# A change to a kernel

A Trainium2 kernel in raw Bass. Each change is traced through the code before it is run; then its result is given, and at the end why.

## The inputs

The reference program's inputs, by name, type and shape:

~~~text
L0_attn_x: float32 [8, 1024, 512]
L0_attn_time_decay: float32 [512]
L0_attn_time_first: float32 [512]
L0_attn_time_mix_k: float32 [1, 1, 512]
L0_attn_time_mix_v: float32 [1, 1, 512]
L0_attn_time_mix_r: float32 [1, 1, 512]
L0_attn_Wk: float32 [512, 512]
L0_attn_Wv: float32 [512, 512]
L0_attn_Wr: float32 [512, 512]
L0_attn_Wo: float32 [512, 512]
L0_ffn_scores: float32 [2048, 8]
L0_ffn_expert_weights: float32 [2048, 2]
L0_ffn_top_experts: int32 [2048, 2]
L0_ffn_w1: float32 [512, 4096]
L0_ffn_w2: float32 [4096, 512]
L0_c: float32 [8, 512]
L0_wmod: float32 [512, 3072]
~~~

## The kernel

This version passes the check below. Parts that the changes do not touch are left out, as marked.

~~~python
import math
from contextlib import ExitStack
import concourse.bass as bass
from concourse import mybir
P = 128
F32 = mybir.dt.float32
F32R = mybir.dt.float32r
ALU = mybir.AluOpType
ACT = mybir.ActivationFunctionType
EPS = 1e-5
LN_EXP_SET = 6
NEG_HUGE = -1e38
GATE_FLOOR = 0.25
# ... lines 14 to 16 left out
B, T, C = 8, 1024, 512
CT = C // P
ST = 512
TT_ = ST // P
STEPS = B * T // ST
# ... lines 22 to 31 left out
MK, MV, MR, MO = range(4)
SPLIT = 3
SCALE1, SHIFT1, SCALE2, SHIFT2 = range(4)
def network(nc, io, per, scratch, out):
    with ExitStack() as ctx:
        def sb(name, shape, dt=F32):
            return ctx.enter_context(nc.sbuf_tensor(name, shape, dt))
        def sem(name):
            return ctx.enter_context(nc.semaphore(name))
# ... lines 41 to 47 left out
        yT = sb("yT", [P, 2, CT, ST])
        wT_at = nc.sbuf_base
        per["wT"] = sb("wT", [P, 4 - SPLIT, CT, C])
# ... lines 51 to 58 left out
        num = sb("num", [P, 2, 2, ST])
        gw = sb("out_weight", [P, 2, 2, ST])
        state_bufs = sb("state_bufs", [P, 2, 2, ST])
        e1, ha = state_bufs[:, 0], state_bufs[:, 1]
        per["siluT"] = sb("siluT", [P, CT, B])
# ... lines 64 to 76 left out
        mix_hi = sb("mix_hi", [P, SPLIT, CT, ST], F32R)
        whole_at = nc.sbuf_base
        whole = sb("whole", [P, SPLIT, CT, ST])
        mix_lo = nc.alloc_sbuf_tensor_at("mix_lo", [P, SPLIT, CT, ST], F32R, offset=whole_at)
        mix = [whole[:, 0], whole[:, 1], whole[:, 2]]
        w_at = nc.sbuf_base
        per["wT_hi"] = sb("wT_hi", [P, SPLIT, CT, C], F32R)
        per["wT_lo"] = sb("wT_lo", [P, SPLIT, CT, C], F32R)
# ... lines 85 to 94 left out
        HALF = CT // 2
        def at(name, shape, offset, dt=F32):
            return nc.alloc_sbuf_tensor_at(name, shape, dt, offset=offset)
        KB = 1024
        def x_raw(name, dt):
            first = at(name + "0", [P, 5, HALF, ST], w_at + 28 * KB, dt)
            late = at(name + "0_late", [P, 2, HALF, ST], hT_at, dt)
            second = at(name + "1", [P, 7, HALF, ST], state_at, dt)
            return ([first[:, i] for i in range(5)] + [late[:, i] for i in range(2)], [second[:, i] for i in range(7)])
        xq, xq_lo = x_raw("xq", F32), x_raw("xq_lo", F32R)
        xq_hi = [at(f"xq_hi{p}", [P, 7, HALF, ST], (w_at, state_at + 28 * KB)[p], F32R) for p in range(PAIRS)]
        x1 = at("x1", [P, TT_, C], w_at + 28 * KB)
        w2_last_hi = at("w2_last_hi", [P, FT, C], w_at + 36 * KB, F32R)
        w2_last_lo = at("w2_last_lo", [P, FT, C], w_at + 40 * KB, F32R)
        f_gate = at("ffn_gate", [P, PAIRS, C], w_at + 44 * KB)
        w1_at = (xin_at, whole_at)
        w1q = [at(f"w1q{q}", [P, 8, HALF, P], w1_at[q]) for q in range(2)]
        w1q_lo = [at(f"w1q_lo{q}", [P, 8, HALF, P], w1_at[q], F32R) for q in range(2)]
        w1q_hi = [at(f"w1q_hi{q}", [P, 7, HALF, P], w1_at[q] + 8 * KB, F32R) for q in range(2)]
        w2raw = at("w2raw", [P, FT, C], whole_at + 15 * KB)
        w2_hi = at("w2_hi", [P, FT, C], whole_at + 19 * KB, F32R)
        w2_lo = [at("w2_lo_first", [P, C], gate_at, F32R), w2_lo_second]
        y_rest = at("y_rest", [P, TOKT - TT_, C], mix_at)
        y = [y_first[:, t] for t in range(TT_)] + [y_rest[:, t] for t in range(TOKT - TT_)]
        h_at, h_hi_at = (yT_at, wT_at), (yT_at + 8 * KB, xres_at)
        hq = [at(f"hq{q}", [P, FT, 2, ST], h_at[q]) for q in range(2)]
        hq_lo = [at(f"hq_lo{q}", [P, FT, 2, ST], h_at[q], F32R) for q in range(2)]
        hq_hi = [at(f"hq_hi{q}", [P, FT, 2, ST], h_hi_at[q], F32R) for q in range(2)]
        proj = [ctx.enter_context(nc.psum_tensor(f"proj{m}", [P, 2, ST], F32)) for m in range(3)]
        misc = ctx.enter_context(nc.psum_tensor("misc", [P, 2, ST], F32))
        up = [proj[0][:, 0], proj[0][:, 1], proj[1][:, 0], proj[1][:, 1]]
        down = [proj[2][:, 0], proj[2][:, 1], misc[:, 0], misc[:, 1]]
        def xT_bank(c, k):
# ... lines 128 to 134 stand in the diff
        gate_rows, gate_abs = xres[0:B, 0:2, :], xres[0:B, 2:4, :]
        pair1 = state[:, 1].rearrange("p a i t -> p (a i t)")
        wmod_ga = pair1[:, 506:506 + CT * C].rearrange("p (k n) -> p k n", k=CT)
        silu_exp, silu_den, silu_rec = (
            pair1[:, i * CT * B:(i + 1) * CT * B].rearrange("p (c b) -> p c b", c=CT) for i in range(3))
        siluT = per["siluT"]
        chan_ps = misc[:, 0, 0:5 * CT]
        cT_ps = misc[:, 1, 0:CT * B].rearrange("p (k b) -> p k b", k=CT)
        wmod2 = xin[:].rearrange("p h t c -> p (h t) c").rearrange("p (k q) c -> p k q c", k=CT)
        mod2_ps = misc[:, 0, 0:2 * CT * B].rearrange("p (q c b) -> p q c b", q=2, c=CT)
        mod1_ps = proj[1][:, 0, 0:2 * CT * B].rearrange("p (q c b) -> p q c b", q=2, c=CT)
        c_loaded = sem("c_loaded")
        chan_loaded = sem("chan_loaded")
        w_loaded = [sem(f"w_loaded{m}") for m in range(4)]
        wmod1_loaded = sem("wmod1_loaded")
        wmod_ga_loaded = sem("wmod_ga_loaded")
        wmod_gb_loaded = sem("wmod_gb_loaded")
        ident_zero = sem("ident_zero")
        ident_ready = sem("ident_ready")
        eps_ready = sem("eps_ready")
        chan_in_psum = sem("chan_in_psum")
        chan_ready = sem("chan_ready")
# ... lines 157 to 165 left out
        gates_in_psum = sem("gates_in_psum")
        gates_taken = sem("gates_taken")
# ... lines 168 to 175 left out
        wt_lo_ready = sem("wt_lo_ready")
        wo_in_psum = sem("wo_in_psum")
        wt_even = sem("wt_even")
        wt_odd = sem("wt_odd")
# ... lines 180 to 192 left out
        hT_ready = sem("hT_ready")
# ... lines 194 to 218 left out
        inv_ready = sem("inv_ready")
        num_added = sem("num_added")
        y_ready = sem("y_ready")
# ... lines 222 to 282 left out
        def over_batches(eng, batch):
            batch(0, first=True, last=False)
            with eng.Fori(1, B - 1) as b:
                batch(b, first=False, last=False)
            batch(B - 1, first=False, last=True)
# ... lines 288 to 293 left out
        def _(sp):
            def load_w1(g, q, static):
                at = slice(g, g + 1) if static else bass.ds(g, 1)
                for i, first in ((0, A11), (1, A21)):
                    sp.dma_start(w1q[q][:, first:first + 2].rearrange("p j k f -> p (j k) f"),
# ... lines 299 to 309 left out
            def load_gate(b):
                sp.dma_start(gate[:], scratch["gates"][0, bass.ds(b, 1), :].to_broadcast([P, C])
# ... lines 312 to 318 left out
            for i, name in enumerate(("mix_k", "mix_v", "mix_r", "decay", "first")):
# ... lines 320 to 323 left out
            for m, name in enumerate(("Wk", "Wv", "Wr", "Wo")):
                sp.dma_start(w_raw[m], io[name].rearrange("(t p) c -> p t c", p=P)).then_inc(w_loaded[m], 16)
# ... lines 326 to 330 left out
            def batch(b, first, left):
                for h in range(2):
                    s = b * 2 + h
                    if first and h == 1:
                        sp.wait_ge(gate_rows_ready, 1)
                        sp.dma_start(scratch["gates"].rearrange("g b c -> b g c"), gate_rows).then_inc(gates_stored, 16)
                        sp.wait_ge(gates_stored, 16)
                        load_gate(b)
                    if not first and h == 1:
# ... lines 340 to 348 left out
                    if not (first and h == 0 or left == 0 and h == 1):
                        residual(s - 1, 1 - h, not first)
# ... lines 351 to 359 left out
            with sp.Fori(1, B - 2) as b:
                batch(b, False, 2)
            batch(B - 2, False, 1)
            batch(B - 1, False, 0)
# ... lines 364 to 384 left out
            for b in range(PAIRS):
                sp.dma_start(f_gate[:, b], per["gates"][1, b:b + 1, :].to_broadcast([P, C])).then_inc(gates_loaded, 16)
# ... lines 387 to 392 left out
        def _(pool):
# ... lines 394 to 401 left out
            def add_states(u, p, q, old):
# ... lines 403 to 407 left out
                pool.dma_start(num[:, q], st[:, 1, :, 0:ST], accum_op=ALU.add).then_inc(num_added, 16)
# ... lines 409 to 428 left out
            pool.wait_ge(x_copied[1], B * 16)
# ... lines 430 to 439 left out
        def _(act):
# ... lines 441 to 466 left out
            def x_leading(p, slot):
# ... lines 468 to 478 left out
                nc.scalar.activation(xq_hi[p][:, slot], xq[p][source], ACT.Copy).then_inc(xhi_ready, 1)
            def w1_leading(g, q, old):
# ... lines 481 to 483 left out
                for a, z in ((A22, S1), (S1, S4 + 1)):
                    nc.scalar.activation(w1q_hi[q][:, a - 1:z - 1], w1q[q][:, a:z], ACT.Copy).then_inc(w1hi_ready, 1)
            def w2_leading(g, dest):
                act.wait_ge(w2_loaded, g * 16 + 16)
                for f in range(FT):
                    nc.scalar.activation(dest[:, f], w2raw[:, f], ACT.Copy).then_inc(w2hi_ready, 1)
            def take_p1(n, q, old):
                if old:
                    act.wait_ge(y_in_psum, n * 8 - 8)
                else:
                    act.wait_ge(o_in_psum, STEPS * 4 - 4)
                act.wait_ge(p1_in_psum, n + 1)
                nc.scalar.activation(hq[q][:, 0, 0], up[0], ACT.Copy).then_inc(p1_taken, 1)
            def gelu(n, q, which, new_q0=False, new_q1=False):
                act.wait_ge((c22_ready, c11_ready, c12_ready, c21_ready)[which], n + 1)
                i, l = ORDER[which]
                nc.scalar.activation(hq[q][:, i, l], hq[q][:, i, l], ACT.Gelu_apprx_tanh).then_inc(gelu_ready, 1)
                act.wait_ge(gelu_ready, n * 4 + which + 1)
                if new_q0:
                    act.wait_ge(o_in_psum, STEPS * 4)
                if new_q1:
                    for half in range(2):
                        act.wait_ge(out_stored[half], STEPS * 16 + 16)
                nc.scalar.activation(hq_hi[q][:, i, l], hq[q][:, i, l], ACT.Copy).then_inc(hhi_ready, 1)
            def transposed_weights(m, cs):
                for c in cs:
                    act.wait_ge(wt_in_psum, 4 * m + c + 1)
# ... lines 511 to 517 stand in the diff
                act.wait_ge(lnv_ready, s + 1)
                nc.scalar.activation(rstd[:], lnv[:], ACT.Exp, scale=-0.5).then_inc(rstd_ready, 1)
            def normalise(s, h):
                act.wait_ge(nmr_ready, s + 1)
                for t in range(TT_):
                    nc.scalar.activation(xin[:, h, t], xin[:, h, t], ACT.Identity, bias=nmr[:, t:t + 1],
                                         scale=rstd[:, t:t + 1]).then_inc(xn_ready, 1)
            def modulate(s, b, cs, first_step):
                act.wait_ge(mod_ready, b + 1)
                act.wait_ge(shift_ready, s + 1)
                if not first_step:
                    act.wait_ge(mixsum_ready, s * 8)
                    act.wait_ge(shiftprod_ready, s * 4)
                for c in cs:
                    act.wait_ge(xnT_in_psum, s * 4 + c + 1)
                    nc.scalar.activation(hT[:, c, 1:ST + 1], misc[:, c % 2], ACT.Identity,
                                         bias=mod[:, SHIFT1, c:c + 1], scale=mod[:, SCALE1, c:c + 1]
                                         ).then_inc(hT_ready, 1)
            def mixprods(s, m, cs, old):
                if old:
                    act.wait_ge(in_psum[m], s * 2)
                for c in cs:
                    if m == 0:
                        act.wait_ge(hT_ready, s * 4 + c + 1)
                    nc.scalar.activation(mix[m][:, c], hT[:, c, 1:ST + 1], ACT.Copy,
                                         scale=per["chan"][:, m, c:c + 1]).then_inc(mixprod_ready, 1)
            def shifted_products(s, old):
                if old:
                    act.wait_ge(in_psum[2], s * 2)
                for k in range(0, CT, 2):
                    if old:
                        act.wait_ge(mix_added[k // 2], s * 16)
                    for c in range(k, k + 2):
                        nc.scalar.activation(mix[2][:, c], hT[:, c, 1:ST + 1], ACT.Copy,
                                             scale=per["chan"][:, 2, c:c + 1]).then_inc(mixprod_ready, 1)
                    for c in range(k, k + 2):
                        nc.scalar.activation(y_first[:, c], hT[:, c, 0:ST], ACT.Copy,
                                             scale=per["one_less_mix"][:, 2, c:c + 1]).then_inc(shiftprod_ready, 1)
            def mix_leading(s, m, by_dma=False):
                for k in range(0, CT, 2):
                    if by_dma:
                        act.wait_ge(mix_added[k // 2], s * 16 + 16)
                    else:
                        act.wait_ge(mixsum_ready, s * 8 + 4 * m + k + 2)
                    nc.scalar.activation(mix_hi[:, m, k:k + 2], mix[m][:, k:k + 2], ACT.Copy).then_inc(mixhi_ready, 1)
            def evacuate_r(u, old):
# ... lines 564 to 566 left out
                nc.scalar.activation(er, proj[2][:], ACT.Relu, bias=per["r_floor"][:, 0:1]).then_inc(r_taken, 1)
# ... lines 568 to 581 left out
            def output_weight(u, p, q, old):
                if old:
                    act.wait_ge(y_ready, u - 1)
                for i in range(2):
                    c = 2 * p + i
                    nc.scalar.activation(gw[:, q, i], kp[:, i], ACT.Relu, bias=per["cap_less_u"][:, c:c + 1],
                                         scale=-1.0).then_inc(gw_arg, 1)
                act.wait_ge(gw_arg, u * 2 + 2)
                nc.scalar.activation(gw[:, q], gw[:, q], ACT.Exp, bias=per["log_cap"][:, 0:1], scale=-1.0
                                     ).then_inc(gw_ready, 1)
            def log_den(u, q):
                act.wait_ge(full_den_ready, u + 1)
                nc.scalar.activation(gw[:, q], gw[:, q], ACT.Ln, scale=LOG_SCALE).then_inc(log_ready, 1)
            def inverse(u, q):
                act.wait_ge(log_ready, u + 1)
                nc.scalar.activation(gw[:, q], gw[:, q], ACT.Exp, bias=per["log_shift"][:, 0:1], scale=-1.0
                                     ).then_inc(inv_ready, 1)
            act.add_instruction(mybir.InstLoadActFuncSet(name=nc.get_next_instruction_name(),
                                                         act_func_set_id=LN_EXP_SET, ins=[], outs=[]))
            act.wait_ge(cT_in_psum, 1)
            nc.scalar.activation(silu_exp[:], cT_ps, ACT.Exp, scale=-1.0).then_inc(c_exp_ready, 1)
            act.wait_ge(chan_ready, 1)
            nc.scalar.activation(per["neg_w"][:], per["chan"][:, 3, :], ACT.Exp).then_inc(decay_ready, 1)
            act.wait_ge(eps_ready, 4)
            rstd_of(0)
            normalise(0, 0)
            transposed_weights(0, range(0, 2))
            act.wait_ge(mod_rows_in_psum, 1)
            nc.scalar.activation(mod_rows[:, 0], proj[1][0:B, 0], ACT.Copy).then_inc(mod_rows_ready, 1)
            modulate(0, 0, range(CT), True)
            mixprods(0, 0, range(CT), False)
            transposed_weights(1, range(0, 2))
            mix_leading(0, 0)
            mixprods(0, 1, range(CT), False)
            transposed_weights(1, range(2, 3))
            mix_leading(0, 1)
            transposed_weights(1, range(3, 4))
            act.wait_ge(const_ready, 3)
# ... lines 620 to 632 stand in the diff
                    u = b * 4 + 2 * h
                    ahead = not (last and h == 1)
                    nb = b + h
                    behind = not (first and h == 0)
                    if ahead:
                        modulate(s + 1, nb, range(CT), False)
                        mixprods(s + 1, 0, range(CT), True)
                    if last and h == 1:
                        chunk_modulate(0, range(0, 2))
                    evacuate_r(u, behind)
                    if ahead:
                        mix_leading(s + 1, 0)
                    log_den(u, 0)
                    inverse(u, 0)
                    if last and h == 1:
# ... lines 648 to 653 stand in the diff
                        w1_leading(0, 0, False)
                    if ahead:
                        mixprods(s + 1, 1, range(CT), True)
                    if not last:
                        rstd_of(s + 2)
                    elif h == 0:
                        chunk_rstd(0)
                        chunk_normalise(0)
                    if not last:
                        shifted_products(s + 1, True)
                    evacuate_r(u + 1, True)
                    if ahead:
                        mix_leading(s + 1, 1)
                    log_den(u + 1, 1)
                    inverse(u + 1, 1)
                    if not last:
                        normalise(s + 2, h)
                    if ahead:
                        if last:
                            mixprods(s + 1, 2, range(CT), True)
                        if not last:
                            mix_leading(s + 1, 2, True)
                        state_weights(u + 2, 0)
                        if last:
                            mix_leading(s + 1, 2)
# ... lines 679 to 710 left out
            def turn(it, first, last):
                for j in range(4):
                    n, q = it * 4 + j, j % 2
                    if first and j < 2:
# ... lines 715 to 728 left out
        def _(pe):
# ... lines 730 to 818 left out
            def transposes(s, h, cs, old):
                pe.wait_ge(xn_ready, s * 4 + 4)
                for c in cs:
                    if c >= 2:
                        pe.wait_ge(hT_ready, s * 4 + c - 1)
                    elif old:
                        pe.wait_ge(res_ready, s * 4 - 8)
                    for t in range(TT_):
                        last = nc.tensor.transpose(misc[:, c % 2, t * P:(t + 1) * P], xin[:, h, t, c * P:(c + 1) * P],
                                                   per["ident"][:])
                    last.then_inc(xnT_in_psum, 1)
            def project(s, h, p, u, ms, old):
                for m in ms:
                    if m < SPLIT:
                        pe.wait_ge(mixlo_ready, s * 2 * SPLIT + 2 * m + 2)
# ... lines 834 to 839 left out
                    for i in range(2):
                        d = 2 * p + i
                        for c in range(CT):
                            if m < SPLIT:
                                hi, lo = (per[w][:, m, c, d * P:(d + 1) * P] for w in ("wT_hi", "wT_lo"))
                                nc.tensor.matmul(proj[m][:, i], hi, mix_hi[:, m, c], start=(c == 0), stop=False)
                                nc.tensor.matmul(proj[m][:, i], hi, mix_lo[:, m, c], start=False, stop=False)
                                last = nc.tensor.matmul(proj[m][:, i], lo, mix_hi[:, m, c], start=False,
                                                        stop=(c == CT - 1))
                            else:
                                last = nc.tensor.matmul(proj[m][:, i], per["wT"][:, m - SPLIT, c, d * P:(d + 1) * P],
                                                        mix[m][:, c], start=(c == 0), stop=(c == CT - 1))
                    last.then_inc(in_psum[m], 1)
            def out_project(s, b, h, ts, ahead):
                pe.wait_ge(y_ready, s * 2 + 2)
                for t in ts:
                    if t >= 2:
                        pe.wait_ge(res_ready, s * 4 + t - 1)
                    elif ahead:
                        pe.wait_ge(hT_ready, s * 4 + 8 + t + 3)
                    else:
                        pe.wait_ge(res_ready, s * 4 - 1 + t)
                        pe.wait_ge(xT_ready, 4)
                    for c in range(CT):
                        last = nc.tensor.matmul(misc[:, t % 2], yT[:, h, c, t * P:(t + 1) * P],
                                                per["wT"][:, MO - SPLIT, c],
                                                start=(c == 0), stop=(c == CT - 1))
                    last.then_inc(o_in_psum, 1)
            def transpose_weights(m, cs=range(CT)):
                pe.wait_ge(w_loaded[m], 16)
                for c in cs:
                    before = 4 * m + c - 2
                    if before >= 0:
                        pe.wait_ge(wt_lo_ready, before + 1)
                    for t in range(CT):
# ... lines 875 to 889 stand in the diff
                for k in range(CT):
                    last = nc.tensor.matmul(dest, siluT[:, k, :], w[:, k, col * C:(col + 1) * C], start=(k == 0),
                                            stop=(k == CT - 1))
                return last
            def second_modulation():
                pe.wait_ge(wmod2_loaded, 16)
                pe.wait_ge(res_ready, STEPS * 4 - 9)
                for q in range(2):
                    for c in range(CT):
                        for k in range(CT):
                            last = nc.tensor.matmul(mod2_ps[:, q, c, :], wmod2[:, k, 1 - q, c * P:(c + 1) * P],
                                                    siluT[:, k, :], start=(k == 0), stop=(k == CT - 1))
                last.then_inc(mod2_in_psum, 1)
            def gates(g):
                pe.wait_ge(hT_ready, 3 + g)
                pe.wait_ge((wmod_ga_loaded, wmod_gb_loaded)[g], 16)
                modulation(misc[0:B, g], (wmod_ga, wmod_gb)[g], 0).then_inc(gates_in_psum, 1)
            pe.wait_ge(ident_ready, 1)
            pe.wait_ge(chan_loaded, 80)
            nc.tensor.transpose(chan_ps, chan_rows, per["ident"][0:5 * CT, 0:5 * CT]).then_inc(chan_in_psum, 1)
            pe.wait_ge(c_loaded, 16)
            for k in range(CT):
                last = nc.tensor.transpose(cT_ps[:, k, :], c_in[:, k * P:(k + 1) * P], per["ident"][0:B, 0:B])
# ... lines 913 to 915 left out
            modulation(proj[1][0:B, SCALE1], wmod1, 1).then_inc(mod_rows_in_psum, 1)
            transpose_weights(MK, range(0, 2))
            modulation(proj[1][0:B, SHIFT1], wmod1, 0).then_inc(mod_rows_in_psum, 1)
            pe.wait_ge(chan_ready, 1)
            transposes(0, 0, range(0, 2), False)
            pe.wait_ge(mod_rows_ready, 2)
            for q in range(2):
                for c in range(CT):
                    last = nc.tensor.transpose(mod1_ps[:, q, c, :], mod_rows[:, q, c * P:(c + 1) * P],
                                               per["ident"][0:B, 0:B])
            last.then_inc(mod1_in_psum, 1)
            transpose_weights(MK, range(2, 3))
            transposes(0, 0, range(2, 3), False)
            transpose_weights(MK, range(3, 4))
            transposes(0, 0, range(3, 4), False)
            transpose_weights(MV, range(0, 2))
            gates(0)
            transpose_weights(MV, range(2, 3))
            pe.wait_ge(wt_lo_ready, 4)
            project(0, 0, 0, 0, range(0, 1), False)
            transpose_weights(MV, range(3, 4))
            transpose_weights(MR, range(0, 2))
            pe.wait_ge(mod1_ready, 2)
            pe.wait_ge(wt_lo_ready, 8)
# ... lines 940 to 952 stand in the diff
                for h in range(2):
                    s = b * 2 + h
                    u = b * 4 + 2 * h
                    ahead = not (last and h == 1)
                    behind = not (first and h == 0)
                    project(s, h, 1, u + 1, range(1, 2), True)
                    if last and h == 1:
                        chunk_transposes(0, range(3, 4))
# ... lines 961 to 966 stand in the diff
                        out_project(s - 1, b - 1 + h, 1 - h, range(2, 4), ahead)
# ... lines 968 to 973 stand in the diff
                        chunk_transposes(0, range(0, 1))
                    if ahead:
                        project(s + 1, 1 - h, 1, u + 3, range(0, 1), True)
                    if not last:
                        transposes(s + 2, h, range(2, 4), True)
                    elif h == 0:
                        chunk_transposes(0, range(1, 2))
                    if ahead:
                        project(s + 1, 1 - h, 0, u + 2, range(2, 3), True)
                    if last and h == 0:
                        chunk_transposes(0, range(2, 3))
            over_batches(pe, batch)
            chunk_transposes(1, range(CT))
            out_project(STEPS - 1, B - 1, 1, range(0, 2), False)
            first_p1(0, 0, 0, 0, False, True)
            first_p2(0, 0, 0, True)
            first_p6(0, 0, 0, False, True)
            first_p5(0, 0, 0, False, True)
            out_project(STEPS - 1, B - 1, 1, range(2, 4), False)
            first_p7(0, 0, 0, False, True)
            chunk_transposes(2, range(CT))
            first_p34(0, 0, 0, True)
# ... lines 996 to 1003 left out
            def turn(it, first, last):
                for j in range(4):
# ... lines 1006 to 1010 left out
                    old, new_x = not (first and j == 0), first and j < 2
# ... lines 1012 to 1024 left out
        def _(dve):
# ... lines 1026 to 1052 left out
            def chunk_neg_mean_rstd(c):
# ... lines 1054 to 1056 left out
                nc.vector.scalar_tensor_tensor(out=f_nmr[:, ts], in0=f_mv[:, ts, 0], scalar=-1.0, in1=f_rstd[:, ts],
                                               op0=ALU.mult, op1=ALU.mult).then_inc(f_nmr_ready, 1)
            def chunk_normalise(c):
                dve.wait_ge(f_nmr_ready, c + 1)
                for t in range(4 * c, 4 * c + 4):
                    nc.vector.tensor_scalar(y[t], y[t], f_rstd[:, t:t + 1], f_nmr[:, t:t + 1], ALU.mult, ALU.add
# ... lines 1063 to 1115 left out
            def scale(n, p, t):
                dve.wait_ge(f_y_ready, n * 8 + t + 1)
                tile = p * 8 + t
                nc.vector.scalar_tensor_tensor(out=y[tile], in0=y[tile], scalar=wsum[:, tile:tile + 1],
                                               in1=f_gate[:, p], op0=ALU.mult, op1=ALU.mult).then_inc(scaled_ready, 1)
            def early_finish(t):
                tile = LATE + t
                dve.wait_ge(f_y_ready, (QUADS - 2) * 8 + TT_ + t + 1)
                nc.vector.scalar_tensor_tensor(out=y[tile], in0=y[tile], scalar=wsum[:, tile:tile + 1],
                                               in1=f_gate[:, 1], op0=ALU.mult, op1=ALU.mult).then_inc(early_scaled, 1)
# ... lines 1126 to 1129 left out
            def last_finish(t):
                tile = LATE + t
                dve.wait_ge(y_in_psum, QUADS * 8 - TT_ + t + 1)
                nc.vector.scalar_tensor_tensor(out=x1[:, t], in0=down[t], scalar=wsum[:, tile:tile + 1],
                                               in1=f_gate[:, 1], op0=ALU.mult, op1=ALU.mult).then_inc(last_scaled, 1)
# ... lines 1135 to 1146 left out
            def neg_mean_rstd(s, old):
# ... lines 1148 to 1151 left out
                nc.vector.scalar_tensor_tensor(out=nmr[:], in0=mv[:, :, 0], scalar=-1.0, in1=rstd[:],
                                               op0=ALU.mult, op1=ALU.mult).then_inc(nmr_ready, 1)
            def shift(s, h, first_step):
# ... lines 1155 to 1159 left out
                else:
                    dve.wait_ge(hT_ready, s * 4)
                    nc.vector.tensor_copy(hT[:, :, 0], hT[:, :, ST]).then_inc(shift_ready, 1)
            def batch_mod(b, wait_free):
                if wait_free:
                    dve.wait_ge(hT_ready, b * 8)
                nc.vector.tensor_copy(mod[:], per["modT"][:, bass.ds(b, 1), 0:2, :].rearrange("p o q c -> p (o q) c")
                                      ).then_inc(mod_ready, 1)
            def add_shifted(s, m, cs):
                for c in cs:
# ... lines 1170 to 1172 left out
                    nc.vector.scalar_tensor_tensor(out=mix[m][:, c], in0=hT[:, c, 0:ST],
                                                   scalar=per["one_less_mix"][:, m, c:c + 1], in1=mix[m][:, c],
                                                   op0=ALU.mult, op1=ALU.add).then_inc(mixsum_ready, 1)
            def mix_rest(s, m, ks):
                for k in ks:
                    dve.wait_ge(mixhi_ready, s * 2 * SPLIT + 2 * m + k // 2 + 1)
                    nc.vector.tensor_tensor(mix_lo[:, m, k:k + 2], mix[m][:, k:k + 2], mix_hi[:, m, k:k + 2],
                                            ALU.subtract).then_inc(mixlo_ready, 1)
# ... lines 1181 to 1188 left out
            def running_max(u, p):
# ... lines 1190 to 1192 left out
                for i in range(2):
                    c = 2 * p + i
                    nc.vector.tensor_tensor_scan(st[:, 0, i, 1:ST + 1], per["w"][:, c:c + 1].to_broadcast([P, ST]),
                                                 proj[0][:, i], st[:, 0, i, 0:1], ALU.add, ALU.max
                                                 ).then_inc(max_ready, 1)
                dve.wait_ge(max_ready, u * 2 + 2)
                nc.vector.tensor_tensor(kp[:], proj[0][:], st[:, 0, :, 0:ST], ALU.subtract).then_inc(kp_ready, 1)
            def denominator_states(u, p):
# ... lines 1201 to 1203 left out
                for i in range(2):
                    nc.vector.tensor_tensor_scan(st[:, 2, i, 1:ST + 1], e1[:, i], ha[:, i], st[:, 2, i, 0:1],
                                                 ALU.mult, ALU.add).then_inc(den_state, 1)
            def weighted_values(u, q):
                dve.wait_ge(in_psum[1], u + 1)
                dve.wait_ge(den_state, u * 2 + 2)
                nc.vector.tensor_tensor(ha[:], ha[:], proj[1][:], ALU.mult).then_inc(e2v_ready, 1)
                dve.wait_ge(gw_ready, u + 1)
                nc.vector.tensor_tensor(num[:, q], gw[:, q], proj[1][:], ALU.mult).then_inc(n2_ready, 1)
            def numerator_states(u, p):
                st = state[:, p]
                dve.wait_ge(e2v_ready, u + 1)
                for i in range(2):
                    nc.vector.tensor_tensor_scan(st[:, 1, i, 1:ST + 1], e1[:, i], ha[:, i], st[:, 1, i, 0:1],
                                                 ALU.mult, ALU.add).then_inc(num_state, 1)
            def denominator(u, p, q):
                dve.wait_ge(n2_ready, u + 1)
                nc.vector.tensor_tensor(gw[:, q], gw[:, q], state[:, p, 2, :, 0:ST], ALU.add).then_inc(den_ready, 1)
            def full_denominator(u, q):
                dve.wait_ge(er_ready, u + 1)
                dve.wait_ge(den_ready, u + 1)
                nc.vector.scalar_tensor_tensor(out=gw[:, q], in0=er, scalar=1.0, in1=gw[:, q], op0=ALU.add,
                                               op1=ALU.mult).then_inc(full_den_ready, 1)
            def output(u, p, q, h, s, wait_free):
                if wait_free:
                    dve.wait_ge(o_in_psum, s * 4 - 4)
                dve.wait_ge(num_added, u * 16 + 16)
                dve.wait_ge(inv_ready, u + 1)
                nc.vector.tensor_tensor(yT[:, h, 2 * p:2 * p + 2], num[:, q], gw[:, q], ALU.mult).then_inc(y_ready, 1)
            def residual(step, b, ts, old):
                dve.wait_ge(gate_loaded, b * 16 + 16)
                for t in ts:
                    dve.wait_ge(o_in_psum, step * 4 + t + 1)
                    if old and t % 2 == 0:
                        dve.wait_ge(out_stored[t // 2], step * 16)
                    nc.vector.tensor_tensor(xres[:, t], misc[:, t % 2], gate[:], ALU.mult).then_inc(res_ready, 1)
            def low_weights(m, cs, both=False):
                for c in cs:
                    if both:
                        dve.wait_ge(wt_in_psum, 4 * m + c + 1)
                        nc.vector.tensor_copy(per["wT_hi"][:, m, c, :], proj[2][:, c % 2]).then_inc(wt_hi_copied, 1)
                        dve.wait_ge(wt_hi_copied, c - 1)
                    else:
                        dve.wait_ge(wt_hi_ready, 4 * m + c + 1 - (2 if m else 0))
                    nc.vector.tensor_tensor(per["wT_lo"][:, m, c, :], proj[2][:, c % 2], per["wT_hi"][:, m, c, :],
# ... lines 1249 to 1255 stand in the diff
                                            1.0 - q, None, ALU.add).then_inc(done, 1)
            dve.wait_ge(chan_in_psum, 1)
            nc.vector.tensor_copy(per["chan"][:].rearrange("p i c -> p (i c)"), chan_ps).then_inc(chan_ready, 1)
            dve.wait_ge(c_exp_ready, 1)
            nc.vector.tensor_scalar(silu_den[:], silu_exp[:], 1.0, None, ALU.add).then_inc(silu_step, 1)
            dve.wait_ge(silu_step, 1)
            nc.vector.reciprocal(silu_rec[:], silu_den[:]).then_inc(silu_step, 1)
            dve.wait_ge(silu_step, 2)
            nc.vector.tensor_tensor(siluT[:], cT_ps, silu_rec[:], ALU.mult).then_inc(silu_step, 1)
            dve.wait_ge(chan_ready, 1)
            nc.vector.tensor_scalar(per["one_less_mix"][:], per["chan"][:, 0:3, :], -1.0, 1.0, ALU.mult, ALU.add
                                    ).then_inc(const_ready, 1)
            nc.vector.tensor_scalar(per["cap_less_u"][:], per["chan"][:, 4, :], -1.0, LOG_CAP, ALU.mult, ALU.add
                                    ).then_inc(const_ready, 1)
# ... lines 1270 to 1282 stand in the diff
            dve.wait_ge(bn_ready, 4)
            shift(0, 0, True)
            aggregate()
            neg_mean_rstd(0, False)
            low_weights(0, range(0, 2))
            dve.wait_ge(mod_rows_in_psum, 2)
            nc.vector.tensor_copy(mod_rows[:, 1], proj[1][0:B, 1]).then_inc(mod_rows_ready, 1)
            dve.wait_ge(mod1_in_psum, 1)
            modulation_rows(mod1_ps, SCALE1, mod1_ready)
            dve.wait_ge(mod1_ready, 2)
            batch_mod(0, False)
            low_weights(0, range(2, CT), both=True)
            dve.wait_ge(const_ready, 3)
            add_shifted(0, 0, range(CT))
            low_weights(1, range(0, 1))
            mix_rest(0, 0, (0, 2))
            low_weights(1, range(1, 2))
            add_shifted(0, 1, range(CT))
            low_weights(1, range(2, 3))
            mix_rest(0, 1, (0, 2))
            low_weights(1, range(3, 4))
            state_start(0, 0, 0)
# ... lines 1305 to 1318 stand in the diff
                    u = b * 4 + 2 * h
                    ahead = not (last and h == 1)
                    behind = not (first and h == 0)
                    if ahead:
                        if h == 1:
                            batch_mod(b + 1, True)
# ... lines 1325 to 1330 stand in the diff
                        output(u - 1, 1, 1, 1 - h, s - 1, False)
                    if ahead:
                        add_shifted(s + 1, 0, range(CT))
                    if not last:
                        stats(s + 2, h, b * 16 + 32, range(0, 2), True)
                    full_denominator(u, 0)
                    state_start(u + 1, 1, h)
                    running_max(u + 1, 1)
                    if ahead:
                        mix_rest(s + 1, 0, (0, 2))
                    output(u, 0, 0, h, s, not first)
                    if not last:
                        stats(s + 2, h, b * 16 + 32, range(2, TT_), True)
                        dve.wait_ge(bn_ready, s * 4 + 12)
                    elif h == 0:
                        chunk_stats(0)
                    else:
                        w1_sums(0, 0)
                    denominator_states(u + 1, 1)
                    if not last:
                        aggregate()
                    weighted_values(u + 1, 1)
                    if not last:
                        neg_mean_rstd(s + 2, True)
                    if last and h == 0:
                        chunk_neg_mean_rstd(0)
                    numerator_states(u + 1, 1)
# ... lines 1358 to 1363 stand in the diff
                    if ahead:
                        state_start(u + 2, 0, 1 - h)
                        mix_rest(s + 1, 1, (0, 2))
                        running_max(u + 2, 0)
                    if last and h == 1:
                        chunk_stats(1)
# ... lines 1370 to 1375 stand in the diff
                        output(u + 1, 1, 1, h, s, not first)
                    if ahead:
                        mix_rest(s + 1, 2, (0, 2))
                    if last and h == 0:
                        dve.wait_ge(mod2_in_psum, 1)
                        modulation_rows(mod2_ps, SCALE2, mod2_ready)
            over_batches(dve, batch)
            w1_rest(0, 0)
            x_rest(0, B11)
            x_rest(0, B21)
            x_sums(0)
            residual(STEPS - 1, B - 1, range(0, 2), True)
            x_rest(0, T2)
            x_rest(0, T1)
            chunk_stats(2)
            chunk_stats(3)
            chunk_neg_mean_rstd(2)
            chunk_neg_mean_rstd(3)
            x_rest(0, T3)
            u_sum(0, 0)
            x_rest(0, B22)
            u5_sum(0, 0)
            x_rest(0, N4)
            residual(STEPS - 1, B - 1, range(2, 4), True)
# ... lines 1400 to 1434 left out
            def turn(it, first, last):
                for j in range(4):
                    if first and j < 2:
                        continue
                    n, q = it * 4 + j, j % 2
                    old = not (first and j == 2)
# ... lines 1441 to 1484 left out
def adaln_rwkv_ffn(nc, io, out):
    with ExitStack() as ctx:
        def sb(name, shape, dt=F32):
            return ctx.enter_context(nc.sbuf_tensor(name, shape, dt))
        scratch = {"gates": nc.dram_tensor("gates", (2, B, C), F32, kind="Internal").ap()}
        per = {
# ... lines 1491 to 1500 left out
            "modT": sb("modT", [P, B, 4, CT]),
            "gates": scratch["gates"],
        }
        network(nc, io, per, scratch, out)
_INS = {
    "L0_attn_x": "x", "L0_attn_time_decay": "decay", "L0_attn_time_first": "first", "L0_attn_time_mix_k": "mix_k",
# ... lines 1507 to 1510 left out
def kernel(**inputs):
# ... lines 1512 to 1517 left out
    for name, short in _INS.items():
        a = _np.ascontiguousarray(inputs[name])
        if short == "x":
            a = a.reshape(B * T, C)
# ... lines 1522 to 1525 left out
    out = nc.dram_tensor("out_0", (B * T, C), _mybir.dt.float32, kind="ExternalOutput").ap()
    adaln_rwkv_ffn(nc, io, out)
    r = _run(nc, [arrays], core_ids=[0])
    return r.results[0]["out_0"].reshape(B, T, C)
~~~

## The check

Each version is built for the chip and then run in the instruction-level simulator with its race detector on. The run must end, and the outputs must be finite and agree with the reference within bounds. A version can fail by a data race, a semaphore race, a deadlock, NaN or inf, wrong values, a read of memory that it has not written, or a refusal by the build. The simulator fills memory that was never written with NaN and refuses most reads of bytes that still belong to an earlier tile.

## Change 1, to the kernel above

~~~diff
--- before.py
+++ after.py
@@ -128,7 +128,7 @@
             return (misc[:, (k + 1) % 2], up[k % 2], down[k % 2], down[k % 2])[c]
         c_in = gate[0:B, :]
         chan_rows = state_bufs[0:5 * CT, 0, 0, 0:P]
-        w_raw = [t[:].rearrange("p a b c -> p (a b) c") for t in (gw, num)] + [yT[:, 1], yT[:, 0]]
+        w_raw = [t[:].rearrange("p a b c -> p (a b) c") for t in (gw, num)] + [yT[:, 0], yT[:, 1]]
         wmod1 = whole[:, 0:2].rearrange("p m c t -> p (m c t)").rearrange("p (k n) -> p k n", k=CT)
         wmod_gb = xres
         mod_rows = ha[0:B, 0:2, :]
@@ -511,7 +511,7 @@
                     nc.scalar.activation(per["wT_hi"][:, m, c, :], proj[2][:, c % 2], ACT.Copy).then_inc(wt_hi_ready, 1)
             def output_weights(c):
                 act.wait_ge(wo_in_psum, c + 1)
-                nc.scalar.activation(per["wT"][:, MO - SPLIT, c, :], proj[2][:, 0], ACT.Copy).then_inc(wt_even, 1)
+                nc.scalar.activation(per["wT"][:, MO - SPLIT, c, :], misc[:, 0], ACT.Copy).then_inc(wt_even, 1)
             def rstd_of(s):
                 act.wait_ge(mv_ready, s * 4 + 4)
                 nc.scalar.activation(lnv[:], mv[:, :, 1], ACT.Ln, bias=per["eps"][:, 0:1]).then_inc(lnv_ready, 1)
@@ -620,13 +620,13 @@
             shifted_products(0, False)
             transposed_weights(2, range(0, 2))
             state_weights(0, 0)
-            mix_leading(0, 2, True)
-            transposed_weights(2, range(2, CT))
-            output_weights(0)
             output_weight(0, 0, 0, False)
-            output_weights(2)
+            act.wait_ge(gates_in_psum, 2)
+            nc.scalar.activation(gate_abs, misc[0:B], ACT.Copy).then_inc(gates_taken, 1)
             rstd_of(1)
             normalise(1, 1)
+            transposed_weights(2, range(2, CT))
+            mix_leading(0, 2, True)
             def batch(b, first, last):
                 for h in range(2):
                     s = b * 2 + h
@@ -648,6 +648,9 @@
                         chunk_modulate(0, range(2, 4))
                     state_weights(u + 1, 1)
                     output_weight(u + 1, 1, 1, behind)
+                    if not behind:
+                        output_weights(0)
+                        output_weights(2)
                     if last and h == 1:
                         x_leading(0, B11)
                         x_leading(0, B21)
@@ -875,15 +878,15 @@
                         last = nc.tensor.transpose(proj[2][:, c % 2, t * P:(t + 1) * P],
                                                    w_raw[m][:, t, c * P:(c + 1) * P], per["ident"][:])
                     last.then_inc(wt_in_psum, 1)
-            def transpose_output_weights(cs):
+            def transpose_output_weights():
                 pe.wait_ge(w_loaded[MO], 16)
-                for c in cs:
+                for c in range(CT):
                     if c < 2:
-                        pe.wait_ge(wt_lo_ready, 4 * SPLIT - 1 + c)
+                        pe.wait_ge(hT_ready, 7 + c)
                     else:
                         pe.wait_ge((wt_even, wt_odd)[c % 2], 1)
                     for t in range(CT):
-                        last = nc.tensor.transpose(proj[2][:, c % 2, t * P:(t + 1) * P],
+                        last = nc.tensor.transpose(misc[:, c % 2, t * P:(t + 1) * P],
                                                    w_raw[MO][:, t, c * P:(c + 1) * P], per["ident"][:])
                     last.then_inc(wo_in_psum, 1)
             def modulation(dest, w, col):
@@ -940,13 +943,10 @@
             project(0, 0, 0, 0, range(1, 2), False)
             gates(1)
             transpose_weights(MR, range(2, 4))
-            transpose_output_weights(range(0, 2))
             project(0, 0, 1, 1, range(0, 1), True)
-            transpose_output_weights(range(2, 4))
-            pe.wait_ge(gates_taken, 3)
+            pe.wait_ge(gates_taken, 1)
             transposes(1, 1, range(0, 2), False)
-            pe.wait_ge(wt_even, 2)
-            pe.wait_ge(wt_odd, 2)
+            pe.wait_ge(wt_lo_ready, 12)
             project(0, 0, 0, 0, range(2, 3), False)
             transposes(1, 1, range(2, 4), False)
             def batch(b, first, last):
@@ -961,6 +961,8 @@
                     project(s, h, 1, u + 1, range(2, 3), True)
                     if behind:
                         out_project(s - 1, b - 1 + h, 1 - h, range(0, 2), ahead)
+                    else:
+                        transpose_output_weights()
                     if ahead:
                         project(s + 1, 1 - h, 0, u + 2, range(0, 1), True)
                     if behind:
@@ -968,6 +970,9 @@
                     if ahead:
                         project(s + 1, 1 - h, 0, u + 2, range(1, 2), True)
                     if not last:
+                        if first and h == 0:
+                            pe.wait_ge(wt_even, 2)
+                            pe.wait_ge(wt_odd, 2)
                         transposes(s + 2, h, range(0, 2), behind)
                     elif h == 0:
                         second_modulation()
@@ -1249,7 +1254,7 @@
                                             ALU.subtract).then_inc(wt_lo_ready, 1)
             def output_weights(c):
                 dve.wait_ge(wo_in_psum, c + 1)
-                nc.vector.tensor_copy(per["wT"][:, MO - SPLIT, c, :], proj[2][:, 1]).then_inc(wt_odd, 1)
+                nc.vector.tensor_copy(per["wT"][:, MO - SPLIT, c, :], misc[:, 1]).then_inc(wt_odd, 1)
             def modulation_rows(ps, first_row, done):
                 for q in range(2):
                     nc.vector.tensor_scalar(per["modT"][:, :, first_row + q, :].rearrange("p b c -> p c b"), ps[:, q],
@@ -1270,13 +1275,14 @@
             dve.wait_ge(decay_ready, 1)
             nc.vector.tensor_scalar(per["w"][:], per["neg_w"][:], -1.0, None, ALU.mult).then_inc(const_ready, 1)
             def gates():
-                dve.wait_ge(gates_in_psum, 2)
-                nc.vector.tensor_scalar(gate_rows, misc[0:B], 0.0, 2.0, ALU.is_ge, ALU.mult).then_inc(gates_taken, 1)
-                nc.vector.tensor_scalar(gate_abs, misc[0:B], -1.0, None, ALU.mult).then_inc(gates_taken, 1)
+                dve.wait_ge(gates_taken, 1)
+                nc.vector.tensor_scalar(gate_rows, gate_abs, 0.0, 2.0, ALU.is_ge, ALU.mult).then_inc(gates_taken, 1)
                 dve.wait_ge(gates_taken, 2)
-                nc.vector.scalar_tensor_tensor(out=gate_abs, in0=gate_abs, scalar=GATE_FLOOR, in1=misc[0:B],
-                                               op0=ALU.max, op1=ALU.max).then_inc(gates_taken, 1)
+                nc.vector.scalar_tensor_tensor(out=gate_abs, in0=gate_abs, scalar=-1.0, in1=gate_abs,
+                                               op0=ALU.mult, op1=ALU.max).then_inc(gates_taken, 1)
                 dve.wait_ge(gates_taken, 3)
+                nc.vector.tensor_scalar(gate_abs, gate_abs, GATE_FLOOR, None, ALU.max).then_inc(gates_taken, 1)
+                dve.wait_ge(gates_taken, 4)
                 nc.vector.scalar_tensor_tensor(out=gate_rows, in0=gate_rows, scalar=1.0, in1=gate_abs,
                                                op0=ALU.subtract, op1=ALU.mult).then_inc(gate_rows_ready, 1)
             stats(0, 0, 16, range(TT_), False)
@@ -1305,14 +1311,10 @@
             running_max(0, 0)
             low_weights(2, range(0, 2))
             stats(1, 1, 16, range(TT_), True)
-            gates()
-            mix_rest(0, 2, (0, 2))
-            low_weights(2, range(2, 4))
-            output_weights(1)
             dve.wait_ge(bn_ready, 8)
             aggregate()
-            output_weights(3)
             neg_mean_rstd(1, True)
+            low_weights(2, range(2, 4))
             def batch(b, first, last):
                 for h in range(2):
                     s = b * 2 + h
@@ -1325,6 +1327,8 @@
                         shift(s + 1, 1 - h, False)
                     denominator_states(u, 0)
                     weighted_values(u, 0)
+                    if not behind:
+                        mix_rest(0, 2, (0, 2))
                     numerator_states(u, 0)
                     denominator(u, 0, 0)
                     if behind:
@@ -1358,6 +1362,9 @@
                     denominator(u + 1, 1, 1)
                     if behind:
                         residual(s - 1, b - 1 + h, range(0, 2), not first)
+                    else:
+                        output_weights(1)
+                        output_weights(3)
                     if ahead:
                         add_shifted(s + 1, 1, range(CT))
                     full_denominator(u + 1, 1)
@@ -1370,6 +1377,8 @@
                         chunk_neg_mean_rstd(1)
                     if behind:
                         residual(s - 1, b - 1 + h, range(2, 4), not first)
+                    else:
+                        gates()
                     if ahead and last:
                         add_shifted(s + 1, 2, range(CT))
                     if not ahead:
~~~

### Trace

1. Hunks in order.
   - `w_raw`: Wr moves to `yT[:, 0]`, Wo to `yT[:, 1]`.
   - ACT `output_weights`: source becomes `misc[:, 0]`.
   - ACT preamble: `output_weight(0,0,0,…)`, a copy `misc[0:B]` to `gate_abs` (`gates_taken`), then `rstd_of(1)`, `normalise(1, 1)`, `transposed_weights(2, 2..3)`, `mix_leading(0, 2, True)`.
   - ACT batch: `output_weights(0)`, `(2)` under `not behind`.
   - PE `transpose_output_weights`: all four c into `misc`, waits `hT_ready` 7 and 8, then `wt_even`/`wt_odd` 1.
   - PE preamble: `gates_taken` 1, then `wt_lo_ready` 12 before `project` m=2.
   - PE batch: Wo transposes in the `else`; `wt_even`/`wt_odd` 2 before `transposes(2, 0, …)`.
   - DVE: `output_weights` reads `misc[:, 1]`; `gates()` is rewritten on `gate_abs`; `mix_rest(0, 2)`, `output_weights(1)`, `(3)` and `gates()` move into the first batch trip, and `low_weights(2, 2..3)` goes last in the preamble.

2. Is raw Wr or Wo overwritten before PE reads it? `output(0, 0, 0, 0, …)` writes `yT[:, 0]`, Wr's new home. Earlier on DVE, `low_weights(2, range(2, 4))` waits `wt_hi_ready` 10, which ACT raises only after `wt_in_psum` 12, so all Wr transposes are done. Wo in `yT[:, 1]` is first overwritten by `output(2, 0, 0, 1, …)` at h=1. DVE's `output_weights(3)` waits `wo_in_psum` 4 at h=0. Both slots hold; indeed the swap is what lets Wo be read this late.

3. Gate PSUM data. `gates(1)` raises `gates_in_psum` to 2; ACT waits for 2 and copies both misc banks to `xres[0:B, 2:4]`. That overwrites `wmod_gb = xres`, but the matmuls reading it have finished at count 2. PE waits `gates_taken` 1 before `transposes(1, 1, 0..1)` reuses misc. ACT may read PSUM and write SBUF, so the operands are legal.

4. Is `gates_taken` racy, being raised by ACT and DVE? DVE raises it only after `dve.wait_ge(gates_taken, 1)`, so the first increment is ACT's; 2, 3 and 4 are DVE's, one at a time. Values: rows = 2·(x>=0); then max(-x, x); then max with 0.25; then (rows-1)·abs. Each step waits for the preceding count, including the write over `gate_abs` after rows read it. This equals the old arithmetic.

5. Does anything use xres between copy and `gates()`? `residual` is skipped at first h=0. At h=1 it waits `gate_loaded` 16, and SP issues that load after `gate_rows_ready` and `gates_stored` 16. The x-load lines on SP are left out; the printed `gate_rows_ready` wait stands at h=1, after DVE's h=0 need.

6. Preamble deadlock. ACT's `rstd_of(1)` needs `mv_ready` 8 from DVE `aggregate()`, which follows `low_weights(2, 0..1)` and `stats`. Those need ACT `transposed_weights(2, 0..1)`, earlier on ACT. PE's Wr c=2, 3 need `wt_lo_ready` 9 and 10 from the same `low_weights`. ACT then takes c=2, 3, and DVE subtracts to 12. `neg_mean_rstd(1)` needs ACT's `rstd_of(1)`; `normalise` needs `nmr_ready` 2. No cycle appears.

7. `project(0,0,0,0, range(2,3))` waits `mixlo_ready` 6, now produced inside DVE's batch. Before it DVE runs `shift(1)`, `denominator_states(0)` and `weighted_values(0)`: these need `hT_ready` 4, state weights, `in_psum[1]` 1 and `gw_ready` 1, all issued earlier. `mix_rest(0, 2)` needs `mixhi_ready` 6 from ACT's last preamble line. PE then passes and runs `transposes(1, 1, 2..3)`, needing `hT_ready` 5 and 6 from ACT `modulate(1)`. That modulate needs `shift_ready` 2, issued by DVE before all this. The counts stay in order: 6 for step 0, then `mix_rest(1, 0)` gives 7 and 8.

8. Does `shift(1)` now write `hT[:, :, 0]` while ACT's `shifted_products(0)` reads it? The old `mix_rest` wait ordered them and has moved later. DVE still waited `wt_hi_ready` 10, raised by ACT copies queued after `shifted_products(0)`; the Trainium skill describes the ScalarE queue as strict FIFO. FIFO issue alone is not a completion claim, and ACT's preamble `mix_leading` gives no data route. A wait inside `shift` may exist in left-out lines. The copies themselves retire in order on one engine, so the completion of a later one covers the read; same-kind reliance carries `wt_in_psum` and others here. The risk is small rather than nil.

9. Similarly, `wmod_ga` lies in `state[:, 1]`, which `running_max(1, 1)` writes. The removed DVE wait on `gates_in_psum` 2 is replaced: ACT waits it before raising `wt_hi_ready` 9, which DVE awaits.

10. `proj[2]`: Wr's c=2, 3 are read by ACT (hi) and DVE (lo). `pe.wait_ge(wt_lo_ready, 12)` covers both banks before `project` m=2; Wo no longer uses it.

11. Wo transposes in misc. c=0 waits `hT_ready` 7, so `modulate(1)` c=2 has read bank 0; c=1 waits 8, freeing bank 1. c=2 waits `wt_even` 1 and c=3 waits `wt_odd` 1. Before `transposes(2, 0, …)` PE waits both at 2. So no PSUM bank is shared by a reader and PE. `out_project(0)` at h=1 comes after those waits, so `wT` is complete.

12. Batch deadlock. PE reaches Wo after `project` m=2 of u=1, whose release comes from ACT `evacuate_r(0)`, after `modulate(1)`. ACT `output_weights(0)` then `(2)` need `wo_in_psum` 1 and 3; c=1 needs no `wt_odd`, so PE reaches 3. ACT goes on to `mixprods(1, 1)` (`in_psum[1]` 2, already issued) and `rstd_of(2)` (`mv_ready` 12). DVE's `neg_mean_rstd(2)` therefore returns, and DVE reaches `output_weights(1)`, raising `wt_odd` to 1. PE does c=3, and DVE's `output_weights(3)` finishes. No DVE line before it needs PE beyond the Wo block: `weighted_values(1)` uses `in_psum[1]` 2 and `gw_ready` 2, both earlier.

13. Later trips: `behind` is true throughout the `Fori` and the last batch, so the new branches are emitted once, at batch 0, h=0. Same-bank and operand rules hold for all new DVE operands, which start at partition 0.

14. No fault is established. The riskiest access is `shift(1)` on `hT[:, :, 0]` with its old ordering moved, closed by DVE's wait for the ACT copies queued later. Next is Wo in misc, closed by `hT_ready` 7/8 and `wt_even`/`wt_odd` 2. The forecast is a pass.

Verdict before the run: it passes the check (chance of passing: 85 in 100).

### Result

The version passed the check.

## Why change 1 passed

A near version failed with a data race:

~~~text
RaceCondition: Single-core race (core 0)
WRITE(yT) without proper synchronization with prior op READ(yT) which is PE instruction #254, but this WRITE is only synchronized with PE instructions through #205.
Prior Instruction I-2151 :  PE Matmult wait:S[hT_ready]>=7 out=[dt.float32@misc_set:[[1024, 128], [1, 128]]] in=[dt.float32@ident_set:[[128, 128], [1, 128]], dt.float32@yT_set:[[4096, 128], [1, 128]]] start_tensor_calc=True stop_tensor_calc=True is_transpose=True tile_size=(128, 128) tile_position=(0, 0) 
[cut]
~~~

From that version to this one:

~~~diff
--- before.py
+++ after.py
@@ -129,5 +129,5 @@
         c_in = gate[0:B, :]
         chan_rows = state_bufs[0:5 * CT, 0, 0, 0:P]
-        w_raw = [t[:].rearrange("p a b c -> p (a b) c") for t in (gw, num)] + [yT[:, 1], yT[:, 0]]
+        w_raw = [t[:].rearrange("p a b c -> p (a b) c") for t in (gw, num)] + [yT[:, 0], yT[:, 1]]
         wmod1 = whole[:, 0:2].rearrange("p m c t -> p (m c t)").rearrange("p (k n) -> p k n", k=CT)
         wmod_gb = xres
@@ -1363,4 +1363,7 @@
                     if behind:
                         residual(s - 1, b - 1 + h, range(0, 2), not first)
+                    else:
+                        output_weights(1)
+                        output_weights(3)
                     if ahead:
                         add_shifted(s + 1, 1, range(CT))
@@ -1376,6 +1379,4 @@
                         residual(s - 1, b - 1 + h, range(2, 4), not first)
                     else:
-                        output_weights(1)
-                        output_weights(3)
                         gates()
                     if ahead and last:
~~~

The easiest place to break was raw Wo in `yT`. The change moves `transpose_output_weights()` into the first batch trip, where nothing orders it before `output(0, 0, 0, 0, …)`, which writes `yT[:, 0, 0:2]`. In the starting kernel Wo lay in `yT[:, 0]`, protected by the preamble's `output_weights(3)`, whose `wo_in_psum` 4 preceded that write.

The swap, `[yT[:, 0], yT[:, 1]]`, keeps it right. Wr, now in `yT[:, 0]`, is read before DVE passes `wt_hi_ready` 10, which follows `wt_in_psum` 12. Wo's half is first written by `output(2, 0, 0, 1, …)`, after DVE's `wo_in_psum` 4.

The near version kept Wo in `yT[:, 0]`. Its message names PE #254, a transpose waiting `hT_ready>=7` (Wo's c=0) and reading `yT`, against a write synchronized only through #205. The write is unnamed; likely `output(0, …)`.

The moved `output_weights(1)` likely prevents a deadlock too (not run): it stood after `running_max(2, 0)`, which needs a projection that PE issues after Wo c=3, and c=3 waits `wt_odd` 1. The wait inside `running_max` is left out.

The rule, from the message: a write must be synchronized with another engine's earlier reads of the same bytes.

The trace in hindsight. The forecast was right. Step 2 decided it, stating that "the swap is what lets Wo be read this late". Step 12 rightly found `wt_odd` reachable in the new place. Recounted: `hT_ready` 7 and 8, `mixlo_ready` 6, `wt_lo_ready` 12, `wt_hi_ready` 10. Step 8 rested partly on left-out lines of `shift` and on completion order within ScalarE; the pass shows no race was reported there, and settles nothing about the chip. Steps 5 and 12 also lean on left-out SP and projection lines.

To carry over. When reads of a staged buffer move later in a kernel, list the first later write to each half of that buffer, and check that its engine has already waited on the last moved read.
